# Two-layer graph network: chunked masked attention, then graph attention, with residuals

A Trainium2 kernel in Tile, and a series of changes to it. Each change is traced through the code, then its result is given.

For each of eight batches the kernel runs 64 attention steps over query block, head pair and key chunk. PE forms logits and products in PSUM, DVE clips against the int8 bounds, the scalar engine takes exponentials and Pool adds. Most work for finished query blocks (output projection, layer norm, Layer1 inputs) and part of the next batch's projection is placed beside the steps through the todo dictionary, and Layer1 then runs 16 groups of products and adds its result into the x4 tiles, which finish stores to out. PE, DVE, Activation and Pool take their instructions in written order, and waits derived from the tile accesses order the engines against each other. Two SP nops per full step, made by fence, order the matmuls of different row halves that write one PSUM bank.

## The reference

~~~python
import numpy as np
import jax
import jax.numpy as jnp
def _softmax(x, axis=-1):
    return jax.nn.softmax(x, axis=axis)
def _gelu(x):
    return jax.nn.gelu(x, approximate=True)
def _silu(x):
    return jax.nn.silu(x)
def _sigmoid(x):
    return jax.nn.sigmoid(x)
def _layernorm(x, axis=-1, eps=1e-5):
    m = jnp.mean(x, axis=axis, keepdims=True)
    v = jnp.var(x, axis=axis, keepdims=True)
    return (x - m) / jnp.sqrt(v + eps)
def _scatter_add(tgt, idx, src, axis=0):
    return tgt.at[idx].add(src)
def _segment_sum(src, seg, n):
    return jax.ops.segment_sum(src, seg, n)
kernel_name = 'mk_adj_preln_d2_adj_256_8f8e17'
def setup_inputs(seed: int = 0):
    np.random.seed(seed)
    _w = jnp.asarray
    def _rec_inputs():
        import jax
        import jax.numpy as jnp
        _gk = jax.random.key(seed)
        x = -0.0005207 + 1.001 * jax.random.normal(jax.random.fold_in(_gk, 1), (8, 2048, 256), jnp.float32)
        _w = (1.0 + jnp.arange(2048, dtype=jnp.float32)) ** -0.5
        _w = _w / _w.mean()
        _pij = jnp.clip(0.0078125 * _w[:, None] * _w[None, :], 0.0, 1.0)
        _a = jax.random.uniform(jax.random.fold_in(_gk, 2), (2048, 2048)) < _pij
        adj = _a.astype(jnp.int32)
        return x, adj
    x, adj = _rec_inputs()
    def _L0_gnn_setup():
        import jax, jax.numpy as jnp
        import numpy as np
        import math
        CHUNK = 256
        NUM_HEADS = 4
        EPS = 1e-05
        key = jax.random.key(seed)
        ks = jax.random.split(key, 12)
        B, N, F = (4, 2048, 256)
        x = jax.random.normal(ks[0], (B, N, F), dtype=jnp.float32)
        adj_matrix = jax.random.randint(ks[1], (N, N), 0, 2, dtype=jnp.int32)
        s = 1.0 / math.sqrt(F)
        Wq = jax.random.normal(ks[2], (F, F), dtype=jnp.float32) * s
        bq = jnp.zeros((F,), dtype=jnp.float32)
        Wk = jax.random.normal(ks[3], (F, F), dtype=jnp.float32) * s
        bk = jnp.zeros((F,), dtype=jnp.float32)
        Wv = jax.random.normal(ks[4], (F, F), dtype=jnp.float32) * s
        bv = jnp.zeros((F,), dtype=jnp.float32)
        Wo = jax.random.normal(ks[5], (F, F), dtype=jnp.float32) * s
        bo = jnp.zeros((F,), dtype=jnp.float32)
        gamma = jnp.ones((F,), dtype=jnp.float32)
        beta = jnp.zeros((F,), dtype=jnp.float32)
        return {'x': x, 'adj_matrix': adj_matrix, 'Wq': Wq, 'bq': bq, 'Wk': Wk, 'bk': bk, 'Wv': Wv, 'bv': bv, 'Wo': Wo, 'bo': bo, 'gamma': gamma, 'beta': beta}
    _L0_gnn_all = _L0_gnn_setup()
    _L0_gnn_in = {k: v for k, v in _L0_gnn_all.items() if k in ('Wq', 'bq', 'Wk', 'bk', 'Wv', 'bv', 'Wo', 'bo', 'gamma', 'beta', )}
    del _L0_gnn_all
    def _L1_gnn_setup():
        import jax, jax.numpy as jnp
        import numpy as np
        IN_F = 256
        OUT_F = 256
        ALPHA = 0.01
        NEG_INF = -1000000000.0
        key = jax.random.key(seed)
        k_inp, k_adj, k_W, k_a = jax.random.split(key, 4)
        inp = jax.random.normal(k_inp, (8, 2048, IN_F), dtype=jnp.float32)
        adj = jax.random.randint(k_adj, (2048, 2048), 0, 2, dtype=jnp.int32)
        gain = 1.414
        lim_W = gain * np.sqrt(6.0 / (IN_F + OUT_F))
        W = jax.random.uniform(k_W, (IN_F, OUT_F), minval=-lim_W, maxval=lim_W, dtype=jnp.float32)
        lim_a = gain * np.sqrt(6.0 / (2 * OUT_F + 1))
        a = jax.random.uniform(k_a, (2 * OUT_F, 1), minval=-lim_a, maxval=lim_a, dtype=jnp.float32)
        return {'inp': inp, 'adj': adj, 'W': W, 'a': a}
    _L1_gnn_all = _L1_gnn_setup()
    _L1_gnn_in = {k: v for k, v in _L1_gnn_all.items() if k in ('W', 'a', )}
    del _L1_gnn_all
    return {
        "x": x,
        "adj": adj,
        "L0_gnn_Wq": _L0_gnn_in["Wq"],
        "L0_gnn_bq": _L0_gnn_in["bq"],
        "L0_gnn_Wk": _L0_gnn_in["Wk"],
        "L0_gnn_bk": _L0_gnn_in["bk"],
        "L0_gnn_Wv": _L0_gnn_in["Wv"],
        "L0_gnn_bv": _L0_gnn_in["bv"],
        "L0_gnn_Wo": _L0_gnn_in["Wo"],
        "L0_gnn_bo": _L0_gnn_in["bo"],
        "L0_gnn_gamma": _L0_gnn_in["gamma"],
        "L0_gnn_beta": _L0_gnn_in["beta"],
        "L1_gnn_W": _L1_gnn_in["W"],
        "L1_gnn_a": _L1_gnn_in["a"],
    }
def reference(x, adj, L0_gnn_Wq, L0_gnn_bq, L0_gnn_Wk, L0_gnn_bk, L0_gnn_Wv, L0_gnn_bv, L0_gnn_Wo, L0_gnn_bo, L0_gnn_gamma, L0_gnn_beta, L1_gnn_W, L1_gnn_a):
    import jax
    import jax.numpy as jnp
    def _L0_gnn_ref(x, adj_matrix, Wq, bq, Wk, bk, Wv, bv, Wo, bo, gamma, beta):
        import jax, jax.numpy as jnp
        import numpy as np
        import math
        CHUNK = 256
        NUM_HEADS = 4
        EPS = 1e-05
        B, N, Fin = x.shape
        H = NUM_HEADS
        Dout = Wq.shape[0]
        Dh = Dout // H
        Nc = N // CHUNK
        q = (x @ Wq.T + bq).reshape(B, N, H, Dh).transpose(0, 2, 1, 3)
        k = (x @ Wk.T + bk).reshape(B, N, H, Dh).transpose(0, 2, 1, 3)
        v = (x @ Wv.T + bv).reshape(B, N, H, Dh).transpose(0, 2, 1, 3)
        kc = k.reshape(B, H, Nc, CHUNK, Dh)
        vc = v.reshape(B, H, Nc, CHUNK, Dh)
        scores = jnp.einsum('bhnd,bhjcd->bhnjc', q, kc) / jnp.sqrt(jnp.asarray(Dh, dtype=q.dtype))
        scores = jnp.clip(scores, -10.0, 10.0)
        mask = adj_matrix.reshape(N, Nc, CHUNK)[None, None]
        scores = jnp.where(mask == 0, jnp.asarray(-10.0, scores.dtype), scores)
        attn = jax.nn.softmax(scores, axis=-1)
        ctx = jnp.einsum('bhnjc,bhjcd->bhnd', attn, vc)
        ctx = ctx.transpose(0, 2, 1, 3).reshape(B, N, Dout)
        out = ctx @ Wo.T + bo
        out = out + x
        mu = jnp.mean(out, axis=-1, keepdims=True)
        var = jnp.mean(jnp.square(out - mu), axis=-1, keepdims=True)
        out = (out - mu) * jax.lax.rsqrt(var + EPS) * gamma + beta
        return out
    def _L1_gnn_ref(inp, adj, W, a):
        import jax, jax.numpy as jnp
        import numpy as np
        IN_F = 256
        OUT_F = 256
        ALPHA = 0.01
        NEG_INF = -1000000000.0
        h = jnp.matmul(inp, W)
        a1 = a[:OUT_F, 0]
        a2 = a[OUT_F:, 0]
        e_src = jnp.einsum('bnf,f->bn', h, a1)
        e_dst = jnp.einsum('bnf,f->bn', h, a2)
        e = jax.nn.leaky_relu(e_src[:, :, None] + e_dst[:, None, :], negative_slope=ALPHA)
        e = jnp.where(adj[None, :, :] == 0, NEG_INF, e)
        attention = jax.nn.softmax(e, axis=-1)
        h_prime = jnp.matmul(attention, h)
        return jax.nn.relu(h_prime)
    h = jnp.maximum(_layernorm(x, axis=-1), 0.0)
    x = x + _L0_gnn_ref(h, adj, L0_gnn_Wq, L0_gnn_bq, L0_gnn_Wk, L0_gnn_bk, L0_gnn_Wv, L0_gnn_bv, L0_gnn_Wo, L0_gnn_bo, L0_gnn_gamma, L0_gnn_beta)
    h = jnp.maximum(_layernorm(x, axis=-1), 0.0)
    x = x + _L1_gnn_ref(h, adj, L1_gnn_W, L1_gnn_a)
    return x
~~~

## The kernel

This version passes the check below.

~~~python
from contextlib import ExitStack
import concourse.bass as bass
import concourse.tile as tile
from concourse import mybir
from concourse.masks import make_identity
from concourse._compat import with_exitstack
F32 = mybir.dt.float32
BF16 = mybir.dt.bfloat16
I32 = mybir.dt.int32
I8 = mybir.dt.int8
AF = mybir.ActivationFunctionType
ALU = mybir.AluOpType
AX = mybir.AxisListType
PSUM = bass.MemoryType.PSUM
P = 128
EPS = 1e-5
HEADS = 4
CHUNK = 256
CLIP = 10.0
SLOPE = 0.01
SHIFT = 30.0
@with_exitstack
def gnn_two_layers(
    ctx: ExitStack,
    tc: tile.TileContext,
    x: bass.AP,
    adj: bass.AP,
    wq: bass.AP,
    bq: bass.AP,
    wk: bass.AP,
    bk: bass.AP,
    wv: bass.AP,
    bv: bass.AP,
    wo: bass.AP,
    bo: bass.AP,
    gamma: bass.AP,
    beta: bass.AP,
    w1: bass.AP,
    a1: bass.AP,
    out: bass.AP,
):
    nc = tc.nc
    B, N, F = x.shape
    FC = F // P
    DH = F // HEADS
    NP = HEADS // 2
    NT = N // P
    NB = 512
    TB = NB // P
    NNB = N // NB
    NCH = N // CHUNK
    KT = CHUNK // P
    SC = float(DH) ** 0.5
    assert F == 256 and DH == 64 and N % NB == 0 and KT == 2
    const = ctx.enter_context(tc.tile_pool(name="const", bufs=1))
    xpool = ctx.enter_context(tc.tile_pool(name="xpool", bufs=2))
    small = ctx.enter_context(tc.tile_pool(name="small", bufs=4))
    ps = ctx.enter_context(tc.tile_pool(name="ps", bufs=2, space=PSUM))
    def ps_s():
        return ps.tile([P, 2, 512], F32, tag="s", name="ps_s")
    def ps_n():
        return ps.tile([P, 512], F32, tag="n", name="ps_n")
    def ps_t():
        return ps.tile([P, 512], F32, tag="t", name="ps_t")
    turn_about = [False, 0]
    def ps_m():
        if turn_about[0]:
            turn_about[1] += 1
            if turn_about[1] % 2:
                return ps_n()
        return ps_t()
    nc.scalar.preload_act_table_set("natural_log_exp_and_others")
    work = ctx.enter_context(tc.tile_pool(name="work", bufs=2, reuse_waits="tile"))
    ident = const.tile([P, P], F32, name="ident")
    make_identity(nc, ident)
    ident_b = const.tile([P, P], BF16, name="ident_b")
    nc.vector.tensor_copy(ident_b, ident)
    neghalf = const.tile([P, TB], F32, name="neghalf")
    nc.gpsimd.memset(neghalf, -0.5)
    negshift = const.tile([P, 1], F32, name="negshift")
    nc.gpsimd.memset(negshift, -SHIFT)
    ones = const.tile([P, DH], F32, name="ones")
    nc.gpsimd.memset(ones, 1.0)
    wqT = const.tile([P, FC, F], F32, name="wqT")
    wkT = const.tile([P, FC, F], F32, name="wkT")
    wvT = const.tile([P, FC, F], F32, name="wvT")
    woT = const.tile([P, FC, F], F32, name="woT")
    w1s = const.tile([P, FC, F + 2], F32, name="w1s")
    bounds = [const.tile([P, NT, NB], I8, name=f"bound{nb}") for nb in range(NNB)]
    lone = const.tile([P, NT], F32, name="lone")
    missing = const.tile([P, NT, 2], F32, name="missing")
    g = const.tile([P, NT, F + 1], F32, name="g")
    nc.gpsimd.memset(g[:, :, F:F + 1], 1.0)
    def row(src):
        return bass.AP(tensor=src.tensor, offset=src.offset, ap=[[0, P], [1, F]])
    def row_bcast(src, name):
        t = const.tile([P, F], F32, name=name)
        nc.sync.dma_start(t, row(src))
        return t
    def column(src, name):
        t = const.tile([P, FC], F32, name=name)
        nc.sync.dma_start(t, src.rearrange("(c p) -> p c", p=P))
        return t
    def load_x(b, nb, tag, bufs):
        t = xpool.tile([P, TB, F], F32, tag=tag, name=tag, bufs=bufs)
        nc.sync.dma_start(t, x[b, nb * NB:(nb + 1) * NB, :].rearrange("(t p) f -> p t f", p=P))
        return t
    def hn_tile(name="hn"):
        return work.tile([P, 2, F], F32, tag="hn", name=name, bufs=5)
    def first(piece):
        piece.first = True
        return piece
    def load_weight(w):
        raw = hn_tile("raw")
        nc.sync.dma_start(raw, w.rearrange("(c p) f -> p c f", p=P))
        return raw
    def turn_weight(raw, wT):
        pt = ps_m()
        for di in range(FC):
            for do in range(FC):
                k = di * FC + do
                nc.tensor.transpose(pt[:, k * P:(k + 1) * P], raw[:, do, di * P:(di + 1) * P], ident)
        nc.vector.tensor_copy(wT.rearrange("p c f -> p (c f)"), pt)
    HALF = N // 2
    def load_rows(t, half):
        rows = xpool.tile([P, HALF], I32, tag="x", name="rows", bufs=NNB)
        nc.sync.dma_start(rows, adj[t * P:(t + 1) * P, half * HALF:(half + 1) * HALF])
        return rows
    def missing_of(rows, t, half):
        z = work.tile([P, HALF], BF16, tag="hn", name="z", bufs=5)
        nc.vector.tensor_scalar(
            z, rows, 0.0, 0.0, op0=ALU.is_equal, op1=ALU.add, accum_out=missing[:, t, half:half + 1]
        )
        return z
    def turn_missing(z):
        pt = ps.tile([P, 8, P], BF16, tag="t", name="ps_z")
        for k in range(8):
            nc.tensor.transpose(pt[:, k, :], z[:, k * P:(k + 1) * P], ident_b)
        return pt
    def keep_bounds(pt, t, half):
        nc.scalar.activation(
            bounds[t // TB][:, half * 8:(half + 1) * 8, (t % TB) * P:(t % TB + 1) * P], pt, AF.Copy,
            scale=-2.0 * CLIP * SC, bias=CLIP * SC,
        )
    def find_lone():
        nc.vector.tensor_reduce(lone, missing, AX.X, ALU.add)
        nc.vector.tensor_scalar(lone, lone, float(N), None, op0=ALU.is_equal)
    def adjacency(t0):
        got = {}
        parts = [(t0 + i, half) for i in range(TB) for half in range(2)]
        def load(i):
            got[i] = load_rows(*parts[i])
        def find(i):
            got[i] = missing_of(got[i], *parts[i])
        def turn(i):
            got[i] = turn_missing(got[i])
        def keep(i):
            keep_bounds(got.pop(i), *parts[i])
        todo = {}
        for i in range(len(parts)):
            for at, piece in ((2 * i - 4, load), (2 * i, find), (2 * i, turn)):
                todo.setdefault(at, []).append(lambda piece=piece, i=i: piece(i))
            todo.setdefault(2 * i + 1, []).append(first(lambda i=i: keep(i)))
        return todo
    def norm_stats(t4, mv, tiles):
        for t in tiles:
            stats = small.tile([P, 6], F32, tag="stats", name="stats")
            nc.vector.bn_stats(stats, t4[:, t, :])
            nc.vector.bn_aggr(mv[:, t, :], stats)
    def norm_power(mv, rn):
        ve = small.tile([P, TB], F32, tag="ve", name="ve", bufs=2)
        nc.vector.tensor_scalar_add(ve, mv[:, :, 1], EPS)
        nc.gpsimd.tensor_tensor(rn[:, 0, :], ve, neghalf, op=ALU.pow)
    def norm_shift(mv, rn):
        nc.vector.scalar_tensor_tensor(
            rn[:, 1, :], mv[:, :, 0], -1.0, rn[:, 0, :], op0=ALU.mult, op1=ALU.mult
        )
    def norm_tiles(tag, bufs):
        mv = small.tile([P, TB, 2], F32, tag="mv", name="mv")
        rn = small.tile([P, 2, TB], F32, tag=tag, name=tag, bufs=bufs)
        return mv, rn
    def normed(t4, rn, t2):
        hn = hn_tile()
        for i in range(2):
            t = 2 * t2 + i
            nc.scalar.activation(
                hn[:, i, :], t4[:, t, :], AF.Relu, bias=rn[:, 1, t:t + 1], scale=rn[:, 0, t:t + 1]
            )
        return hn
    def transposed(hns, c):
        pt = ps_m()
        for t in range(TB):
            nc.tensor.transpose(pt[:, t * P:(t + 1) * P], hns[t // 2][:, t % 2, c * P:(c + 1) * P], ident)
        return pt
    class Projection:
        def __init__(self, b):
            self.b = b
            self.q = self.k = self.v = None
            self.x, self.mv, self.rn, self.hns, self.hT = {}, {}, {}, {}, {}
        def load(self, nb):
            self.x[nb] = load_x(self.b, nb, "xp", 2)
        def stats(self, nb, tiles):
            if tiles[0] == 0:
                self.mv[nb], self.rn[nb] = norm_tiles("krn", 2 * NNB)
            norm_stats(self.x[nb], self.mv[nb], tiles)
            if tiles[-1] == TB - 1:
                norm_power(self.mv[nb], self.rn[nb])
        def shift(self, nb):
            norm_shift(self.mv[nb], self.rn[nb])
        def norm(self, nb, t2):
            self.hns.setdefault(nb, []).append(normed(self.x[nb], self.rn[nb], t2))
        def turn(self, nb, c):
            if c == 0:
                self.hT[nb] = work.tile([P, FC, NB], F32, tag="hT", name="hT")
            pt = transposed(self.hns[nb], c)
            if c == 0:
                nc.vector.tensor_copy(self.hT[nb][:, 0, :], pt)
            else:
                nc.scalar.activation(self.hT[nb][:, 1, :], pt, AF.Copy)
        def tiles(self):
            self.q = [work.tile([P, N], F32, tag=f"q{i}", name=f"q{i}", bufs=1) for i in range(NP)]
            self.k = [work.tile([P, N], F32, tag=f"k{i}", name=f"k{i}", bufs=1) for i in range(NP)]
        def qk(self, nb):
            cols = slice(nb * NB, (nb + 1) * NB)
            for w, b_c, dst in ((wqT, bq_c, self.q), (wkT, bk_c, self.k)):
                for do in range(FC):
                    pp = ps_m()
                    for di in range(FC):
                        nc.tensor.matmul(
                            pp, w[:, di, do * P:(do + 1) * P], self.hT[nb][:, di, :],
                            start=di == 0, stop=di == FC - 1,
                        )
                    nc.scalar.activation(dst[do][:, cols], pp, AF.Identity, bias=b_c[:, do:do + 1])
        def values(self, nb):
            if self.v is None:
                self.v = work.tile([P, NT, F], F32, tag="v", name="v", bufs=1)
            for t2 in range(TB // 2):
                pp = ps_m()
                for i in range(2):
                    t = 2 * t2 + i
                    for di in range(FC):
                        nc.tensor.matmul(
                            pp[:, i * F:(i + 1) * F], self.hT[nb][:, di, t * P:(t + 1) * P], wvT[:, di, :],
                            start=di == 0, stop=di == FC - 1,
                        )
                t0 = nb * TB + 2 * t2
                nc.vector.tensor_tensor(
                    self.v[:, t0:t0 + 2, :], pp.rearrange("p (i f) -> p i f", i=2),
                    bv_r[:, None, :].to_broadcast([P, 2, F]), op=ALU.add,
                )
    SYNC = mybir.DependencyInfo(mybir.DependencyClass.Sync, mybir.DependencyReason.DATA)
    def fence(before, after):
        nop = nc.sync.nop()
        for x in before:
            tc.add_manual_dep(nop.ins, x.ins.name, SYNC, reason="both write one bank of PSUM")
        for x in after:
            tc.add_manual_dep(x.ins, nop.ins.name, SYNC, reason="both write one bank of PSUM")
    class Attention:
        STEPS = [(nb, p, j) for nb in range(NNB) for p in range(NP) for j in range(NCH)]
        def __init__(self, proj):
            self.q, self.k, self.v = proj.q, proj.k, proj.v
            self.s, self.e, self.both, self.num, self.total, self.rz, self.ctxT = ({} for _ in range(7))
        def logits(self, n, i, kt):
            nb, p, j = self.STEPS[n]
            rows = slice(i * DH, (i + 1) * DH)
            for c in range(2):
                at = (j * KT + kt) * P + c * DH
                nc.tensor.matmul(
                    self.s[n][i][c * DH:(c + 1) * DH, kt, :], self.k[p][rows, at:at + DH],
                    self.q[p][rows, nb * NB:(nb + 1) * NB], start=True, stop=True,
                )
        def values(self, n, half, kt, start=False, stop=False):
            nb, p, j = self.STEPS[n]
            rows = slice(half * DH, (half + 1) * DH)
            made = []
            for i in range(2):
                h = 2 * p + i
                made.append(nc.tensor.matmul(
                    self.num[n][i * DH:(i + 1) * DH, :], self.v[rows, j * KT + kt, h * DH:(h + 1) * DH],
                    self.e[n][rows, i * KT + kt, :], start=start, stop=stop,
                ))
            return made
        def sums(self, n, half, start=False, stop=False):
            rows = slice(half * DH, (half + 1) * DH)
            return [
                nc.tensor.matmul(
                    self.total[n][i * DH:(i + 1) * DH, :], ones[rows, :], self.both[n][rows, i, :],
                    start=start, stop=stop,
                )
                for i in range(2)
            ]
        def products(self, n, m):
            if n is not None:
                self.s[n] = [ps_s() for _ in range(2)]
            if m is not None:
                self.num[m] = ps_n()
            if n is not None and m is not None:
                self.logits(n, 0, 0)
                self.values(m, 1, 0, start=True)
                self.logits(n, 0, 1)
                upper = self.values(m, 1, 1)
                self.total[m] = ps_t()
                lower_sums = self.sums(m, 0, start=True)
                self.logits(n, 1, 0)
                lower = self.values(m, 0, 0)
                self.logits(n, 1, 1)
                self.values(m, 0, 1, stop=True)
                upper_sums = self.sums(m, 1, stop=True)
                fence(upper, lower)
                fence(lower_sums, upper_sums)
            elif n is not None:
                for kt in range(KT):
                    for i in range(2):
                        self.logits(n, i, kt)
            elif m is not None:
                nb, p, j = self.STEPS[m]
                for kt in range(KT):
                    for i in range(2):
                        h = 2 * p + i
                        nc.tensor.matmul(
                            self.num[m][i * DH:(i + 1) * DH, :],
                            self.v[:, j * KT + kt, h * DH:(h + 1) * DH], self.e[m][:, i * KT + kt, :],
                            start=kt == 0, stop=kt == KT - 1,
                        )
                self.total[m] = ps_t()
                for i in range(2):
                    nc.tensor.matmul(
                        self.total[m][i * DH:(i + 1) * DH, :], ones, self.both[m][:, i, :],
                        start=True, stop=True,
                    )
        def exponentials(self, n, i):
            nb, p, j = self.STEPS[n]
            if i == 0:
                self.e[n] = work.tile([P, 2 * KT, NB], F32, tag="e", name="e", bufs=3)
            e = self.e[n][:, i * KT:(i + 1) * KT, :]
            nc.vector.scalar_tensor_tensor(
                e, self.s[n][i], -CLIP * SC, bounds[nb][:, j * KT:(j + 1) * KT, :], op0=ALU.max, op1=ALU.min
            )
            nc.scalar.activation(e, e, AF.Exp, scale=1.0 / SC)
        def add(self, n):
            self.both[n] = work.tile([P, 2, NB], F32, tag="both", name="both")
            e = self.e[n].rearrange("p (i k) q -> p k i q", k=KT)
            nc.gpsimd.tensor_tensor(self.both[n], e[:, 0], e[:, 1], op=ALU.add)
        def invert(self, n):
            rz = self.rz[n] = work.tile([P, NB], F32, tag="rz", name="rz", bufs=3)
            nc.scalar.activation(rz, self.total.pop(n), AF.Ln)
            nc.scalar.activation(rz, rz, AF.Exp, scale=-1.0)
            del self.e[n], self.both[n]
        def scale(self, n):
            nb, p, j = self.STEPS[n]
            num, rz = self.num.pop(n), self.rz[n]
            if (p, j) == (0, 0):
                self.ctxT[nb] = work.tile([P, NP, NB], F32, tag="ctx", name="ctxT")
            dst = self.ctxT[nb][:, p, :] if j == 0 else rz
            nc.vector.tensor_tensor(dst, num, rz, op=ALU.mult)
        def gather(self, n):
            nb, p, j = self.STEPS[n]
            rz = self.rz.pop(n)
            if j > 0:
                dst = self.ctxT[nb][:, p, :]
                nc.gpsimd.tensor_tensor(dst, dst, rz, op=ALU.add)
        def period(self, n):
            steps = len(self.STEPS)
            front = n if n < steps else None
            back = n - 2 if 0 <= n - 2 < steps else None
            close = n - 3 if 0 <= n - 3 < steps else None
            self.products(front, back)
            if close is not None:
                self.scale(close)
            if front is not None:
                self.exponentials(front, 0)
            if 0 <= n - 1 < steps:
                self.add(n - 1)
            if back is not None:
                self.invert(back)
            if front is not None:
                self.exponentials(front, 1)
            if close is not None:
                self.gather(close)
    class Between:
        def __init__(self, nb, proj, attention, sd, sums):
            self.nb, self.proj, self.attention, self.sd, self.sums = nb, proj, attention, sd, sums
            self.hn0, self.pp, self.hns = {}, {}, []
        def load(self):
            self.x4 = load_x(self.proj.b, self.nb, "x", NNB)
        def residual(self, t2):
            self.hn0[t2] = normed(self.x4, self.proj.rn[self.nb], t2)
        def output(self, t2):
            ctxT = self.attention.ctxT[self.nb]
            pp = self.pp[t2] = ps_m()
            for i in range(2):
                t = 2 * t2 + i
                for c in range(FC):
                    nc.tensor.matmul(
                        pp[:, i * F:(i + 1) * F], ctxT[:, c, t * P:(t + 1) * P], woT[:, c, :],
                        start=c == 0, stop=c == FC - 1,
                    )
        def take(self, t2):
            if t2 == 0:
                self.o4 = work.tile([P, TB, F], F32, tag="o4", name="o4", bufs=1)
                self.mv, self.rn = norm_tiles("rn", 4)
            nc.vector.tensor_tensor(
                self.o4[:, 2 * t2:2 * t2 + 2, :], self.pp[t2].rearrange("p (i f) -> p i f", i=2),
                self.hn0[t2], op=ALU.add,
            )
        def bias(self):
            nc.vector.tensor_tensor(
                self.o4, self.o4, bo_r[:, None, :].to_broadcast([P, TB, F]), op=ALU.add
            )
        def stats(self, tiles):
            norm_stats(self.o4, self.mv, tiles)
            if tiles[-1] == TB - 1:
                norm_power(self.mv, self.rn)
        def shift(self):
            norm_shift(self.mv, self.rn)
        def scaled(self):
            for t in range(TB):
                o = self.o4[:, t, :]
                nc.scalar.activation(
                    o, o, AF.Identity, bias=self.rn[:, 1, t:t + 1], scale=self.rn[:, 0, t:t + 1]
                )
        def gamma(self):
            nc.vector.tensor_tensor(
                self.o4, self.o4, gamma_r[:, None, :].to_broadcast([P, TB, F]), op=ALU.mult
            )
        def beta(self):
            nc.vector.tensor_tensor(
                self.x4, self.x4, beta_r[:, None, :].to_broadcast([P, TB, F]), op=ALU.add
            )
        def add(self):
            nc.gpsimd.tensor_tensor(self.x4, self.x4, self.o4, op=ALU.add)
        def stats1(self, tiles):
            if tiles[0] == 0:
                self.mv1, self.rn1 = norm_tiles("rn", 4)
            norm_stats(self.x4, self.mv1, tiles)
            if tiles[-1] == TB - 1:
                norm_power(self.mv1, self.rn1)
        def shift1(self):
            norm_shift(self.mv1, self.rn1)
        def norm1(self, t2):
            self.hns.append(normed(self.x4, self.rn1, t2))
        def turn1(self, c):
            self.pt = transposed(self.hns, c)
        def keep1(self, c):
            if c == 0:
                self.hT = work.tile([P, FC, NB], F32, tag="hT", name="hT")
            nc.scalar.activation(
                self.hT[:, c, :], self.pt, AF.Copy, accum_out=self.sums[:, self.nb, c:c + 1]
            )
        def values(self, t):
            pp = self.pp[t] = ps_m()
            for di in range(FC):
                nc.tensor.matmul(
                    pp[:, 0:F + 2], self.hT[:, di, t * P:(t + 1) * P], w1s[:, di, :],
                    start=di == 0, stop=di == FC - 1,
                )
        def keep(self, t):
            pp = self.pp[t]
            at = self.nb * TB + t
            nc.scalar.activation(g[:, at, 0:F], pp[:, 0:F], AF.Copy)
            nc.vector.tensor_copy(self.sd[:, :, at], pp[:, F:F + 2])
        def beside(self):
            return {
                0: [self.load],
                3: [lambda: self.residual(0), lambda: self.output(0)],
                4: [first(lambda: self.take(0)), lambda: self.residual(1), lambda: self.output(1)],
                5: [first(lambda: self.take(1))],
                6: [self.bias],
                7: [lambda: self.stats(range(0, 2))],
                8: [lambda: self.stats(range(2, 4))],
                9: [self.shift, self.scaled, self.beta],
                10: [self.gamma, self.add],
                11: [lambda: self.stats1(range(0, 2))],
                12: [lambda: self.stats1(range(2, 4))],
                13: [self.shift1, lambda: self.norm1(0), lambda: self.norm1(1)],
                14: [lambda: self.turn1(0)],
                15: [first(lambda: self.keep1(0)), lambda: self.turn1(1)],
                16: [first(lambda: self.keep1(1)), lambda: self.values(0)],
                17: [first(lambda: self.keep(0)), lambda: self.values(1)],
                18: [first(lambda: self.keep(1)), lambda: self.values(2)],
                19: [first(lambda: self.keep(2)), lambda: self.values(3)],
                20: [first(lambda: self.keep(3))],
            }
    class Layer1:
        def __init__(self, b, xs, sd, sums):
            self.b, self.xs, self.sd, self.sums = b, xs, sd, sums
            self.src = {}
        def mean(self):
            hsum = small.tile([P, FC], F32, tag="hsum", name="hsum", bufs=1)
            nc.vector.tensor_reduce(hsum, self.sums.rearrange("p n c -> p c n"), AX.X, ALU.add)
            pm = ps_m()[:, 0:F]
            for c in range(FC):
                nc.tensor.matmul(
                    pm, hsum[:, c:c + 1].to_broadcast([P, P]), w1s[:, c, 0:F], start=c == 0, stop=c == FC - 1
                )
            self.average = work.tile([P, F], F32, tag="mean", name="mean", bufs=1)
            nc.scalar.activation(self.average, pm, AF.Relu, scale=1.0 / N)
        def targets(self):
            self.cd = small.tile([P, 2, NT], F32, tag="cd", name="cd", bufs=2)
            nc.scalar.activation(self.cd[:, 0, :], self.sd[:, 1, :], AF.Exp)
            nc.scalar.activation(self.cd[:, 1, :], self.sd[:, 1, :], AF.Exp, scale=SLOPE, bias=negshift)
        def sources(self, nb):
            pt = ps_m() if nb < 2 or nb % 2 else ps_s()[:, 0, :]
            for i in range(TB):
                t = TB * nb + i
                nc.tensor.transpose(
                    pt[:, i * P:(i + 1) * P], self.sd[:, 0, t:t + 1].to_broadcast([P, P]), ident
                )
            self.src[nb] = work.tile([P, NB], F32, tag="hn", name="src", bufs=5)
            nc.scalar.activation(self.src[nb], pt, AF.Exp, scale=1.0 - SLOPE, bias=negshift)
        def weights(self, nb, j4):
            w = work.tile([P, 4, NB], F32, tag="e", name="w", bufs=3)
            for i in range(4):
                j = 4 * j4 + i
                nc.vector.tensor_scalar(
                    w[:, i, :], self.src[nb], self.cd[:, 0, j:j + 1], self.cd[:, 1, j:j + 1],
                    op0=ALU.mult, op1=ALU.max,
                )
                if i % 2:
                    two = w[:, i - 1:i + 1, :]
                    nc.vector.scalar_tensor_tensor(
                        two, bounds[nb][:, j - 1:j + 1, :], 0.0, two, op0=ALU.is_gt, op1=ALU.mult
                    )
            return w
        def accumulators(self, nb):
            if nb % 2 == 0:
                return [a[:, i, :] for a in (ps_s(), ps_s()) for i in range(2)]
            return [ps_n(), ps_t(), ps_n(), ps_t()]
        def products(self, accs, w, j4):
            for i in range(4):
                j = 4 * j4 + i
                for t in range(TB):
                    nc.tensor.matmul(
                        accs[t][:, 0:F + 1], w[:, i, t * P:(t + 1) * P], g[:, j, :],
                        start=j == 0, stop=j == NT - 1,
                    )
        def finish(self, nb, accs):
            x4 = self.xs[nb]
            for t in range(TB):
                acc = accs[t]
                rz = small.tile([P, 1], F32, tag="rz1", name="rz1")
                nc.vector.tensor_scalar(rz, acc[:, F:F + 1], 1e-37, None, op0=ALU.max)
                nc.vector.reciprocal(rz, rz)
                r = work.tile([P, F], F32, tag="r", name="r")
                nc.scalar.activation(r, acc[:, 0:F], AF.Relu, scale=rz)
                nc.vector.scalar_tensor_tensor(
                    r, self.average, lone[:, nb * TB + t:nb * TB + t + 1], r, op0=ALU.mult, op1=ALU.add
                )
                nc.gpsimd.tensor_tensor(x4[:, t, :], x4[:, t, :], r, op=ALU.add)
            nc.sync.dma_start(out[self.b, nb * NB:(nb + 1) * NB, :].rearrange("(t p) f -> p t f", p=P), x4)
    E = mybir.EngineType
    ctx.enter_context(tc.manual_schedule(engines={E.PE, E.DVE, E.Activation, E.Pool}))
    STEPS = len(Attention.STEPS)
    PER = STEPS // NNB
    proj = Projection(0)
    turn_about[0] = True
    raws = {}
    proj.load(0)
    for name, w in (("q", wq), ("k", wk), ("v", wv)):
        raws[name] = load_weight(w)
    bq_c = column(bq, "bq_c")
    bk_c = column(bk, "bk_c")
    bv_r = row_bcast(bv, "bv_r")
    proj.load(1)
    nearest = [(t, half) for t in range(TB) for half in range(2)]
    rows = {i: load_rows(*nearest[i]) for i in range(4)}
    proj.stats(0, range(TB))
    for name, wT in (("q", wqT), ("k", wkT), ("v", wvT)):
        turn_weight(raws[name], wT)
    proj.shift(0)
    proj.norm(0, 0)
    proj.norm(0, 1)
    proj.turn(0, 0)
    proj.turn(0, 1)
    proj.tiles()
    bo_r = row_bcast(bo, "bo_r")
    gamma_r = row_bcast(gamma, "gamma_r")
    beta_r = row_bcast(beta, "beta_r")
    for nb in range(NNB):
        if nb + 1 < NNB:
            proj.stats(nb + 1, range(TB))
            proj.shift(nb + 1)
            proj.norm(nb + 1, 0)
            proj.norm(nb + 1, 1)
        for i in (2 * nb, 2 * nb + 1):
            pt = turn_missing(missing_of(rows.pop(i), *nearest[i]))
            keep_bounds(pt, *nearest[i])
            if i + 4 < len(nearest):
                rows[i + 4] = load_rows(*nearest[i + 4])
        proj.qk(nb)
        if nb + 1 < NNB:
            proj.turn(nb + 1, 0)
            proj.turn(nb + 1, 1)
        if nb + 2 < NNB:
            proj.load(nb + 2)
        proj.values(nb)
    def layer1_weight():
        nc.sync.dma_start(w1s[:, :, 0:F], w1.rearrange("(c p) f -> p c f", p=P))
    def layer1_vector(i):
        a_r = work.tile([P, F], F32, tag="r", name="a_r")
        nc.sync.dma_start(a_r, row(a1[i * F:(i + 1) * F, 0]))
        prod = hn_tile("prod")
        for c in range(FC):
            nc.vector.scalar_tensor_tensor(
                prod[:, c, :], w1s[:, c, 0:F], 1.0, a_r, op0=ALU.mult, op1=ALU.mult,
                accum_out=w1s[:, c, F + i:F + i + 1],
            )
    once = {
        1: [lambda: raws.update(o=load_weight(wo)), layer1_weight],
        4: [lambda: turn_weight(raws["o"], woT)],
        5: [lambda: layer1_vector(0)],
        6: [lambda: layer1_vector(1)],
        NNB * PER - PER: [find_lone],
    }
    for nb in range(1, NNB):
        for at, pieces in adjacency(nb * TB).items():
            once.setdefault(max((nb - 1) * PER + at, 0), []).extend(pieces)
    for piece in once.pop(0):
        piece()
    att = Attention(proj)
    att.period(0)
    att.period(1)
    for b in range(B):
        sd = small.tile([P, 2, NT], F32, tag="sd", name="sd", bufs=2)
        sums = small.tile([P, NNB, FC], F32, tag="sums", name="sums", bufs=2)
        blocks = [Between(nb, proj, att, sd, sums) for nb in range(NNB)]
        last = blocks[NNB - 1]
        ahead = Projection(b + 1) if b + 1 < B else None
        todo = {}
        def at(n, *pieces):
            todo.setdefault(n, []).extend(pieces)
        for nb in range(NNB - 1):
            for n, pieces in blocks[nb].beside().items():
                at((nb + 1) * PER + n, *pieces)
        if b == 0:
            for n, pieces in once.items():
                at(n, *pieces)
        at(STEPS - 6, last.load)
        at(STEPS, lambda: last.residual(0), lambda: last.residual(1))
        if ahead:
            for nb in range(NNB):
                start = 2 + PER * nb - (nb > 0)
                if nb == 0:
                    ahead.load(0)
                else:
                    at(start - 8, lambda nb=nb: ahead.load(nb))
                at(start, lambda nb=nb: ahead.stats(nb, range(0, 2)))
                at(start + 1, lambda nb=nb: ahead.stats(nb, range(2, 4)))
                at(start + 2, lambda nb=nb: ahead.shift(nb))
            at(STEPS - 11, lambda: ahead.load(0))
            at(STEPS - 10, lambda: ahead.load(1))
            at(STEPS - 5, lambda: ahead.norm(0, 0))
            at(STEPS - 4, lambda: ahead.norm(0, 1))
            at(STEPS - 3, lambda: ahead.turn(0, 0))
            at(STEPS - 2, lambda: ahead.turn(0, 1))
            at(STEPS, ahead.tiles, lambda: ahead.norm(1, 0), lambda: ahead.norm(1, 1), lambda: ahead.qk(0))
        turn_about[0] = False
        for n in sorted(todo):
            if n < 2:
                for piece in todo.pop(n):
                    piece()
        for n in range(2, STEPS + 2):
            pieces = todo.pop(n, [])
            for piece in pieces:
                if hasattr(piece, "first"):
                    piece()
            att.period(n)
            for piece in pieces:
                if not hasattr(piece, "first"):
                    piece()
        late = [piece for n in sorted(todo) for piece in todo[n]]
        def some(k):
            for _ in range(min(k, len(late))):
                late.pop(0)()
        turn_about[0] = True
        att.period(STEPS + 2)
        some(2)
        last.output(0)
        last.output(1)
        last.take(0)
        last.take(1)
        last.bias()
        last.stats(range(TB))
        some(2)
        if ahead:
            ahead.load(2)
            ahead.turn(1, 0)
            ahead.turn(1, 1)
            ahead.values(0)
        last.shift()
        last.scaled()
        last.gamma()
        last.beta()
        last.add()
        some(len(late))
        if ahead:
            ahead.norm(2, 0)
            ahead.norm(2, 1)
            ahead.load(3)
            ahead.qk(1)
        last.stats1(range(TB))
        last.shift1()
        if ahead:
            ahead.turn(2, 0)
            ahead.turn(2, 1)
            ahead.values(1)
        last.norm1(0)
        last.norm1(1)
        if ahead:
            ahead.norm(3, 0)
            ahead.norm(3, 1)
            ahead.qk(2)
        last.turn1(0)
        last.keep1(0)
        last.turn1(1)
        last.keep1(1)
        if ahead:
            ahead.values(2)
            ahead.turn(3, 0)
            ahead.turn(3, 1)
        for t in range(TB):
            last.values(t)
            last.keep(t)
        one = Layer1(b, [blk.x4 for blk in blocks], sd, sums)
        if ahead:
            ahead.qk(3)
        one.targets()
        one.sources(0)
        one.sources(1)
        if ahead:
            ahead.values(3)
        one.mean()
        pieces = [(nb, j4) for nb in range(NNB) for j4 in range(NT // 4)]
        ws, accs = {0: one.weights(0, 0)}, {}
        for i, (nb, j4) in enumerate(pieces):
            if i + 1 < len(pieces):
                ws[i + 1] = one.weights(*pieces[i + 1])
            if j4 == 0:
                accs[nb] = one.accumulators(nb)
            if j4 == 1 and nb + 1 < NNB and nb + 1 not in one.src:
                one.sources(nb + 1)
            one.products(accs[nb], ws.pop(i), j4)
            if j4 == 0 and nb > 0:
                one.finish(nb - 1, accs.pop(nb - 1))
            if ahead and i == len(pieces) - 3:
                proj = ahead
                att = Attention(proj)
                att.period(0)
            if ahead and i == len(pieces) - 2:
                att.period(1)
        one.finish(NNB - 1, accs.pop(NNB - 1))
_INS = [
    "x", "adj", "L0_gnn_Wq", "L0_gnn_bq", "L0_gnn_Wk", "L0_gnn_bk", "L0_gnn_Wv", "L0_gnn_bv",
    "L0_gnn_Wo", "L0_gnn_bo", "L0_gnn_gamma", "L0_gnn_beta", "L1_gnn_W", "L1_gnn_a",
]
def kernel(**inputs):
    import numpy as _np
    import concourse.bacc as _bacc
    import concourse.tile as _tile
    from concourse import mybir as _mybir
    from concourse.bass_utils import run_bass_kernel_spmd as _run
    nc = _bacc.Bacc("TRN2", target_bir_lowering=False, num_devices=1)
    arrays, args = {}, []
    for name in _INS:
        a = _np.ascontiguousarray(inputs[name])
        arrays[f"in_{name}_dram"] = a
        args.append(nc.dram_tensor(f"in_{name}_dram", a.shape, _mybir.dt.from_np(a.dtype), kind="ExternalInput").ap())
    shape = tuple(arrays["in_x_dram"].shape)
    args.append(nc.dram_tensor("out_0_dram", shape, F32, kind="ExternalOutput").ap())
    with _tile.TileContext(nc) as tc:
        gnn_two_layers(tc, *args)
    r = _run(nc, [arrays], core_ids=[0])
    return r.results[0]["out_0_dram"]
~~~

## The check

Each version is built for the chip and then run in the instruction-level simulator with its race detector on. The run must end, and the outputs must be finite and agree with the reference within bounds. A version can fail by a data race (a PSUM bank conflict among them), a semaphore race, a deadlock, NaN or inf, wrong values, a read of memory that it has not written, or a refusal by the build. The simulator fills memory that was never written with NaN and refuses most reads of bytes that still belong to an earlier tile. Tile gives a tile its slot at its first write; tiles of one tag take their slots in the order in which the code first writes them, while other ready work may be reordered; a deadlock over slots is found when the kernel is built.

## Change 1, to the kernel above

~~~diff
--- before.py
+++ after.py
@@ -547,9 +547,12 @@
                     r, self.average, lone[:, nb * TB + t:nb * TB + t + 1], r, op0=ALU.mult, op1=ALU.add
                 )
                 nc.gpsimd.tensor_tensor(x4[:, t, :], x4[:, t, :], r, op=ALU.add)
-            nc.sync.dma_start(out[self.b, nb * NB:(nb + 1) * NB, :].rearrange("(t p) f -> p t f", p=P), x4)
+        def store(self, nb):
+            nc.sync.dma_start(
+                out[self.b, nb * NB:(nb + 1) * NB, :].rearrange("(t p) f -> p t f", p=P), self.xs[nb]
+            )
     E = mybir.EngineType
-    ctx.enter_context(tc.manual_schedule(engines={E.PE, E.DVE, E.Activation, E.Pool}))
+    ctx.enter_context(tc.manual_schedule(engines={E.PE, E.DVE, E.Activation, E.Pool, E.SP}))
     STEPS = len(Attention.STEPS)
     PER = STEPS // NNB
     proj = Projection(0)
@@ -617,6 +620,7 @@
             once.setdefault(max((nb - 1) * PER + at, 0), []).extend(pieces)
     for piece in once.pop(0):
         piece()
+    stored = []
     att = Attention(proj)
     att.period(0)
     att.period(1)
@@ -629,6 +633,7 @@
         todo = {}
         def at(n, *pieces):
             todo.setdefault(n, []).extend(pieces)
+        at(5, *stored)
         for nb in range(NNB - 1):
             for n, pieces in blocks[nb].beside().items():
                 at((nb + 1) * PER + n, *pieces)
@@ -742,6 +747,8 @@
             one.products(accs[nb], ws.pop(i), j4)
             if j4 == 0 and nb > 0:
                 one.finish(nb - 1, accs.pop(nb - 1))
+            if j4 == 1 and nb > 0:
+                one.store(nb - 1)
             if ahead and i == len(pieces) - 3:
                 proj = ahead
                 att = Attention(proj)
@@ -749,6 +756,9 @@
             if ahead and i == len(pieces) - 2:
                 att.period(1)
         one.finish(NNB - 1, accs.pop(NNB - 1))
+        stored = [lambda one=one: one.store(NNB - 1)]
+        if not ahead:
+            stored.pop()()
 _INS = [
     "x", "adj", "L0_gnn_Wq", "L0_gnn_bq", "L0_gnn_Wk", "L0_gnn_bk", "L0_gnn_Wv", "L0_gnn_bv",
     "L0_gnn_Wo", "L0_gnn_bo", "L0_gnn_gamma", "L0_gnn_beta", "L1_gnn_W", "L1_gnn_a",
~~~

The change moves the output DMA from finish into a new store method, issues it one group of products later or, for a batch's last block, at step 5 of the next batch, and puts SP under the manual schedule. Two things are to be checked: whether store(NNB - 1) is issued before the load that reuses its "x" slot, and whether SP's written order leaves no circular wait among stores, loads and fence nops.

The "x" tag has 4 slots, and a batch fills them with xs[0] to xs[3]. `if j4 == 1 and nb > 0:` issues store(0) to store(2), each after its finish. store(3) goes through `stored` to `at(5, *stored)`, and in the last batch `stored.pop()()` issues it at once. The next batch's first "x" load is blocks[0].load at step 16. All four stores are written before it, so every slot it can take is released by earlier instructions, and all 32 blocks reach out.

The Trainium skill's DMA page puts a DMA's semaphore wait on the issuing sequencer, so SP's order counts. store(3) waits for Pool's adds in finish(3), written before period(2); periods 0 and 1 make no fence. In batch 0's steps, find(i) is written before load(i + 2), so until the last rows are found two rows and two x4 tiles at most share the slots. Each "xp" load follows the last use of the tile two loads back. Only fences point forward: matmuls wait for a nop written after them. Between those matmuls and the nops, products issues no load or store, and each nop waits for matmuls earlier on PE. No circle closes.

Verdict: it passes the check.

Result: the version passed the check.

## Change 2, to the kernel above

~~~diff
--- before.py
+++ after.py
@@ -425,7 +425,7 @@
             )
         def beta(self):
             nc.vector.tensor_tensor(
-                self.x4, self.x4, beta_r[:, None, :].to_broadcast([P, TB, F]), op=ALU.add
+                self.o4, self.o4, beta_r[:, None, :].to_broadcast([P, TB, F]), op=ALU.add
             )
         def add(self):
             nc.gpsimd.tensor_tensor(self.x4, self.x4, self.o4, op=ALU.add)
~~~

The change makes beta() add beta_r to self.o4 in place, where it previously added it to self.x4. Two things are to be checked: whether the order of beta and gamma in beside() and in the last block's sequence gives the reference's values for the inputs used, and whether beta's access to o4 is ordered after scaled and before add.

In beside(), step 9 runs `[self.shift, self.scaled, self.beta]` and step 10 runs `[self.gamma, self.add]`. For blocks 0 to 2, o4 therefore becomes (normalised + beta) * gamma, which expands to normalised * gamma + beta * gamma. The last block runs last.gamma() before last.beta() and yields normalised * gamma + beta. setup_inputs builds gamma with `jnp.ones((F,)` and beta with `jnp.zeros((F,)` for every seed. With gamma equal to 1 and beta equal to 0, both orders give the reference's layer norm.

scaled writes o4 on the scalar engine, beta and gamma update it in place on DVE, and add reads it on Pool. All are accesses to one tile, so the derived waits put beta behind the four activations of scaled and add behind both DVE updates. DVE's new wait is for activations written before beta, which depend on work written earlier still, shift among it, so no circle arises. x4 now reaches add straight from its load, and residual's earlier reads of it are still ordered before add's write.

Verdict: it passes the check.

Result: the version passed the check.

## Change 3, on top of change 1

~~~diff
--- before.py
+++ after.py
@@ -633,7 +633,6 @@
         todo = {}
         def at(n, *pieces):
             todo.setdefault(n, []).extend(pieces)
-        at(5, *stored)
         for nb in range(NNB - 1):
             for n, pieces in blocks[nb].beside().items():
                 at((nb + 1) * PER + n, *pieces)
~~~

The change removes the line that places the pieces held in stored at step 5 of each batch. Two things are to be checked: whether each batch's xs[NNB - 1] reaches its rows of out through some remaining call, and whether the "x" slot that xs[NNB - 1] holds is released before the next batch's load that takes it.

After each batch, `stored = [lambda one=one: one.store(NNB - 1)]` replaces the list. With `at(5, *stored)` gone, the one remaining use of the list is `stored.pop()()` under `if not ahead:`, which holds only for b = 7. The line `one.store(nb - 1)` runs for nb = 1, 2 and 3, so it covers blocks 0, 1 and 2 and never block 3. That makes 24 stores plus one, 25 of the 32 blocks. For batches 0 to 6 the lambda is built, then overwritten uncalled, and nothing else writes out[b, 1536:2048, :].

The slot of xs[3] is last accessed by Pool's `nc.gpsimd.tensor_tensor(x4[:, t, :], x4[:, t, :], r, op=ALU.add)` in finish(3), which is written before the next batch's first "x" load at step 16. The slot is released and nothing waits forever, so the run ends.

The loss lies at the first place: seven blocks of 512 rows, the first at row 1536 of batch 0, keep the NaN of memory that was never written.

Verdict: it produces NaN or inf.

Result: the version produced NaN or inf.

~~~text
output 0 (8, 2048, 256): relative error nan (under 2e-2 is asked for); farthest at (0, 1536, 0): nan for -1.0153056383132935; 917504 of 4194304 elements are not finite
~~~

## Change 4, to the kernel above

~~~diff
--- before.py
+++ after.py
@@ -272,23 +272,19 @@
         def values(self, n, half, kt, start=False, stop=False):
             nb, p, j = self.STEPS[n]
             rows = slice(half * DH, (half + 1) * DH)
-            made = []
             for i in range(2):
                 h = 2 * p + i
-                made.append(nc.tensor.matmul(
+                nc.tensor.matmul(
                     self.num[n][i * DH:(i + 1) * DH, :], self.v[rows, j * KT + kt, h * DH:(h + 1) * DH],
                     self.e[n][rows, i * KT + kt, :], start=start, stop=stop,
-                ))
-            return made
+                )
         def sums(self, n, half, start=False, stop=False):
             rows = slice(half * DH, (half + 1) * DH)
-            return [
+            for i in range(2):
                 nc.tensor.matmul(
                     self.total[n][i * DH:(i + 1) * DH, :], ones[rows, :], self.both[n][rows, i, :],
                     start=start, stop=stop,
                 )
-                for i in range(2)
-            ]
         def products(self, n, m):
             if n is not None:
                 self.s[n] = [ps_s() for _ in range(2)]
@@ -298,16 +294,14 @@
                 self.logits(n, 0, 0)
                 self.values(m, 1, 0, start=True)
                 self.logits(n, 0, 1)
-                upper = self.values(m, 1, 1)
+                self.values(m, 1, 1)
                 self.total[m] = ps_t()
-                lower_sums = self.sums(m, 0, start=True)
+                self.sums(m, 0, start=True)
                 self.logits(n, 1, 0)
-                lower = self.values(m, 0, 0)
+                self.values(m, 0, 0)
                 self.logits(n, 1, 1)
                 self.values(m, 0, 1, stop=True)
-                upper_sums = self.sums(m, 1, stop=True)
-                fence(upper, lower)
-                fence(lower_sums, upper_sums)
+                self.sums(m, 1, stop=True)
             elif n is not None:
                 for kt in range(KT):
                     for i in range(2):
~~~

The change removes both fence calls from products, and values and sums no longer return their matmuls. Two things are to be checked: whether the upper-row and lower-row matmuls of values cannot write the bank of num[m] at the same time, and whether sums(m, 0) and sums(m, 1) are likewise kept apart in the bank of total[m].

In period(2), products has n = 2 and m = 0. values(m, 1, 1) takes its operands from rows 64 to 127 of v and e, and values(m, 0, 0) takes them from rows 0 to 63. For i = 0 both write `self.num[n][i * DH:(i + 1) * DH, :]`, partitions 0 to 63 of the same one-bank ps_n tile. Between them stand the rest of values(m, 1, 1), sums(m, 0) and logits(n, 1, 0). Their waits concern Pool's both, a ps_t slot and DVE's reads of the previous s tiles; none waits for the upper matmuls of this period.

Both are on PE, yet program order does not separate them. The Trainium skill's TensorE page has matmuls on different row groups running concurrently, starting about 4 ns apart, and its PSUM page says different row tiles may not access one bank at once and leaves that to software.

sums(m, 0) and sums(m, 1) form the same unordered pair in total[m]. sums(m, 1) is written last of the matmuls in products, so the race in num[m] is met first, at values(m, 0, 0).

Verdict: it fails with a data race.

Result: the version failed with a data race.

~~~text
PsumBankConflict: PSUM bank conflict (core 0): PE WRITE(ps_n_579) and the earlier PE WRITE(ps_n_579) both use PSUM bank 0, partitions 0-31, and nothing orders them: the earlier instruction is PE instruction #275 and engine PE is only synchronized with PE instructions through #268. PSUM collision: two Tensor Engine matmuls from different row tiles (stationary operands at SBUF partitions 64 and 0, tiling mode 64x64) write the same PSUM bank quadrant (partitions 0-63 and 0-63) without ordering. The PE array runs different row tiles of one tiling mode concurrently; on trn2 this is NRT error 1004 (PSUM_COLLISION) at 4 or more fp32 columns per matmul and silently wrong sums at 1-2 columns. Order the two with a semaphore wait, or put them on different banks. (neuron-cc's scheduler fences such pairs, in a pass concourse does not run; Tile serializes the accesses to each PSUM bank.)
[cut]
~~~
